# A change to a kernel

A Trainium2 kernel in raw Bass. Each change is traced through the code before it is run; then its result is given, and at the end why.

## The inputs

From the reference program:

~~~python
kernel_name = 'mk_early_fusion_d1_tok_img256_r4_c5a8d3'
~~~

The reference program's inputs, by name, type and shape:

~~~text
x: float32 [4, 64, 128, 64]
txt: float32 [4, 128, 64]
L0_tok_W: float32 [64, 1152]
L0_attn_W_in: float32 [128, 64]
L0_attn_conv_w: float32 [64, 1, 4]
L0_attn_conv_b: float32 [64]
L0_attn_W_bc: float32 [128, 64]
L0_attn_b_bc: float32 [128]
L0_attn_W_lam: float32 [64, 64]
L0_attn_b_lam: float32 [64]
L0_attn_A: float32 [64, 64]
L0_attn_W_out: float32 [64, 64]
L0_ffn_Wq_pk: float32 [64, 512]
L0_ffn_pk_keys: float32 [2, 64, 8, 32]
L0_ffn_Wq: float32 [64, 512]
L0_ffn_keys_table: float32 [32768, 64]
L0_ffn_values_table: float32 [32768, 64]
L0_ffn_Wo: float32 [512, 64]
~~~

## The kernel

This version passes the check below. Parts that the changes do not touch are left out, as marked.

~~~python
from contextlib import ExitStack
import numpy as np
import concourse.bass as bass
from concourse import mybir
F32 = mybir.dt.float32
BF16 = mybir.dt.bfloat16
U32 = mybir.dt.uint32
U16 = mybir.dt.uint16
ALU = mybir.AluOpType
ACT = mybir.ActivationFunctionType
AX = mybir.AxisListType
P = 128
BATCH, CHANNELS, TIME, VARS = 4, 64, 128, 64
PATCH, STRIDE = 16, 8
PATCHES = TIME // STRIDE
FREQS = PATCH // 2 + 1
DIM = 64
TEXT = 128
TOKENS = VARS * PATCHES
LEN = TOKENS + TEXT
TILES = LEN // P
STATE = 64
TAPS = 4
PAIRS = STATE // 2
CHUNKS = 3
CH = LEN // CHUNKS
UNITS = CHUNKS * PAIRS
LAG = 5
# ... lines 29 to 35 stand in the diff
PLACES = [sum(LIMITS[:a]) for a in range(TOP)]
CANDS = sum(LIMITS)
LOWEST = float(np.finfo(np.float32).min)
MASKED = -1e30
LN_EPS = 1e-5
DECAY_EPS = 1e-6
SCAN_EARLY, SCAN_LATE, SCAN_RATE, SCAN_LEAD = 8, 6, 4, 36
DENSE_LEAD, DENSE_LEAST = 10, 4
RANK_EARLY, RANK_LATE, RANK_RATE, RANK_LEAD = 14, 10, 7, 22
DENSE_FROM = 2
DENSE_HEADS = (6, 7)
ALL_TILES = BATCH * TILES
ALL_CHUNKS = BATCH * CHUNKS
ALL_STEPS = 4 * ALL_TILES
AHEAD = 6
SLOTS = 3
# ... lines 52 to 58 left out
CUT = TOP + 0.5
# ... lines 60 to 64 left out
def dense_tile(g):
    return g // 3 >= DENSE_FROM
def dense_head(g, h):
    return dense_tile(g) and h in DENSE_HEADS
def gather_heads(g):
    return tuple(h for h in range(HEADS) if not dense_head(g, h))
def row_groups(g):
    heads = gather_heads(g)
    return [heads[i:i + GROUP] for i in range(0, len(heads), GROUP)]
def rank_pieces(g):
    halves = [(what, half) for what in (MAX_A, FIND_A, REPLACE_A, MAX_B, FIND_B) for half in range(2)]
    pairs = [(what, 0) for what in (PAIR_VALUES, PAIR_ROWS, BEST_A, BEST_B, SHIFT)]
    rows = [(what, k) for k in range(len(row_groups(g))) for what in (COMPARE, ADD_UP)]
# ... lines 78 to 83 stand in the diff
GROUP_AT = {key: i for i, key in enumerate((g, h[0]) for g in range(ALL_TILES) for h in row_groups(g))}
DENSE_UNITS = [(n, d) for n in range(DENSE_FROM, ALL_CHUNKS) for d in range(len(DENSE_HEADS))]
DENSE_TICKS = len(DENSE_UNITS) * KEY_CHUNKS
DENSE_LAG = 2
CHUNK_TICKS = len(DENSE_HEADS) * KEY_CHUNKS
DENSE = []
for _k in range(0, DENSE_TICKS, CHUNK_TICKS):
    DENSE += [None, *range(_k, _k + CHUNK_TICKS)] + [None] * DENSE_LAG
SCAN = []
for _n in range(ALL_CHUNKS):
    SCAN += [_n * PAIRS + _p for _p in range(PAIRS)]
    if _n == 0 or _n % CHUNKS == CHUNKS - 1:
        SCAN += [None] * LAG
SCAN_AT = {u: j for j, u in enumerate(SCAN) if u is not None}
# ... lines 98 to 105 left out
def make_plan():
    plan = [("tok", 0, 0), ("tok", 0, 1), *[("front", 0, k) for k in range(4)], ("keys",)]
# ... lines 108 to 114 left out
    ranks = [(g, piece) for g in range(1, ALL_TILES) for piece in rank_pieces(g)]
    unprepared = []
    for step in range(ALL_STEPS):
# ... lines 118 to 151 left out
        if t < ALL_TILES and t // 3 < outed and (not ranks or ranks[0] > (simmed, (FIND_B, 1))):
# ... lines 153 to 156 left out
        while ranks and len(pieces) < (RANK_EARLY if early else RANK_LATE if late else RANK_RATE):
# ... lines 158 to 160 left out
            if piece[0] >= COMPARE and step < 4 * (t - AHEAD) + 4:
# ... lines 162 to 194 left out
    plan += [("normal", ALL_STEPS - 1), ("finish", ALL_TILES - 1), ("close", ALL_TILES - 1)]
# ... lines 196 to 198 left out
def wide_keys(name, a):
    if name == "keys":
# ... lines 201 to 212 left out
def wide_steps():
    out = ["weff"]
    for name, *a in PLAN:
        out += wide_keys(name, a)
        if name == "step":
            g, pair = divmod(a[0] - 1, 4)
            heads = (2 * pair, 2 * pair + 1)
            gaps = {0: ("score", g, heads[0]), 2: ("turned", g, heads[0]), 3: ("score", g, heads[1]),
                    5: ("turned", g, heads[1])}
            for i, (_, _, _, chores) in enumerate(a[1]):
                out += [gaps[i]] if a[0] and i in gaps else []
                for what, *c in chores:
                    out += wide_keys(what, c)
    return out
def small_steps():
    out = []
    for name, *a in PLAN:
# ... lines 230 to 236 stand in the diff
    out = []
    for name, *a in PLAN:
        chores = [c for period in a[1] for c in period[3]] if name == "step" else [(name, *a)]
        for what, *c in chores:
            if what == "front" and c[1] == 0:
                out += [("in", c[0])]
            elif what == "out" and c[1] == 1:
                out += [("out", c[0])]
    return {key: i for i, key in enumerate(out)}
NORM_AT = norms()
class Count:
    def __init__(self, filled, drained, steps):
        self.filled, self.drained = filled, drained
        self.at = {key: i for i, key in enumerate(steps)}
    def before(self, key):
        return self.at[key]
    def after(self, key):
        return self.at[key] + 1
def program(nc, x, text, text_t, w_tok, dft, w_in, conv_w, conv_b, w_bc, b_bc, w_lam, b_lam, decay, w_out,
            w_qpk, keys, w_q, tables, dense_tables, w_o, ident_d, fold_d, causal_d, out):
    with ExitStack() as ctx:
# ... lines 258 to 261 left out
        def sem(name):
            return ctx.enter_context(nc.semaphore(name))
        wide = ps("wide", [P, 3, 512])
        small = ps("small", [P, 512])
# ... lines 266 to 271 left out
        ident = sb("ident", [P, P])
# ... lines 273 to 296 left out
        place_of = sb("place_of", [P, CANDS, TOP], U16)
# ... lines 298 to 318 left out
        top_v = sb("top_v", [P, 2 * HEADS, TOP])
        top_i = sb("top_i", [P, 2 * HEADS, TOP], U32)
        idx1 = sb("idx1", [P, HEADS, TOP])
        cand = sb("cand", [P, HEADS, CANDS])
        best = sb("best", [P, HEADS, TOP])
        best_at = sb("best_at", [P, HEADS, TOP], U32)
        hot_f = sb("hot_f", [P, GROUP * CANDS * TOP // 2])
        hot_u = hot_f[:].bitcast(U16)
        hot = hot_u.rearrange("p (h c j) -> p h c j", c=CANDS, j=TOP)
        marks = hot_u[:, 0:2 * TOP * KEYS].rearrange("p (s j k) -> p s j k", s=2, k=KEYS)
        cand_i = hot_f[:, 0:HEADS * CANDS].rearrange("p (h c) -> p h c", c=CANDS)
        best_of = sb("best_of", [P, HEADS, TOP], U16)
        cand_of = sb("cand_of", [P, HEADS * CANDS, 2], U16)
        expo = sb("expo", [P, HEADS, TOP])
        zmax = sb("zmax", [P, HEADS])
        zsum = sb("zsum", [P, HEADS])
        zinv = sb("zinv", [P, AHEAD, HEADS])
        row_i = sb("row_i", [P, AHEAD, HEADS * TOP], U32)
        weight = sb("weight", [P, AHEAD, HEADS, TOP])
        apart = sb("apart", [P, 2, 2, KEYS])
        flags = sb("flags", [P, 2, CANDS])
        taken = sb("taken", [P, 2, TOP])
        depth = sb("depth", [P, 2, 2, TOP, 2], U16)
        top_of = sb("top_of", [P, 2, 2, TOP, 2], U16)
        natural = sb("natural", [P, 2, 4, 2, KEYS], BF16)
        rows = sb("rows", [P, SLOTS, TOP, ROW])
        vals = sb("vals", [P, TILES, HEADS, DIM])
        k_nat = sb("k_nat", [P, 2, DIM])
# ... lines 347 to 361 left out
        t_ring = sb("t_ring", [P, TABLE_SLOTS, TABLE_PART, ROW])
        acc_t = sb("acc_t", [P, 2, 2, CH])
        rows_flat = rows[:].rearrange("p h j r -> p (h j r)")
# ... lines 365 to 367 left out
        x2_late = vals[:].rearrange("p t h d -> p (t h d)")[:, 0:64 * VARS].rearrange("p (t v) -> p t v", v=VARS)
# ... lines 369 to 380 left out
        small_use = Count(sem("small_filled"), sem("small_drained"), small_steps())
# ... lines 382 to 400 left out
        carried = sem("carried")
        cy_ready = sem("cy_ready")
        y_summed = sem("y_summed")
        gated = sem("gated")
        h1_copied = sem("h1_copied")
        rank_step = sem("rank_step")
        sims_used = sem("sims_used")
        shifted = sem("shifted")
        expo_ready = sem("expo_ready")
        row_i_ready = sem("row_i_ready")
        weight_ready = sem("weight_ready")
        natural_ready = sem("natural_ready")
# ... lines 413 to 419 stand in the diff
        stored = sem("stored")
        table_in = [sem(f"table_in{i}") for i in range(TABLE_SLOTS)]
        s_ready = sem("s_ready")
        e_ready = sem("e_ready")
        m_ready = sem("m_ready")
        r_ready = sem("r_ready")
        summed = sem("summed")
        acc_copied = sem("acc_copied")
        loads = [
            (ident[:], ident_d), (fold[:], fold_d), (causal[:], causal_d), (wqpk_s, w_qpk), (keys_s, keys),
            (win[:, 0, :], w_in[:, 0:DIM]), (win[:, 1, :], w_in[:, DIM:]), (win[:, 2, :], w_in[:, DIM:]),
            (cw[0:DIM, :], conv_w), (cw[DIM:P, :], conv_w), (cb[0:DIM, :], conv_b), (cb[DIM:P, :], conv_b),
# ... lines 432 to 438 left out
        def plain(eng):
            eng.sem_inc(passed, 1)
# ... lines 441 to 443 left out
        def tile_of(g):
            return slice(g % TILES * P, (g % TILES + 1) * P)
        def pair_at(step):
            return divmod(step, 4)
        def slot(g, h):
            return GATHER_AT[g, h] % SLOTS
        def landed(eng, g, h):
            eng.wait_ge(gathered[slot(g, h)], 16 * TOP * (GATHER_AT[g, h] // SLOTS + 1))
        block = ctx.enter_context(nc.Block())
        @block.sync
        def _(sync):
# ... lines 455 to 458 left out
            def load_half(b, half):
                lo = 64 * half
                place = x_place(b, half)
                if half and b:
                    sync.wait_ge(wide_use.filled, wide_use.after(("tok", b, 0)))
# ... lines 464 to 478 left out
            def store(g):
                b, t = divmod(g, TILES)
                sync.wait_ge(wide_use.drained, wide_use.after(("fin", g)))
                sync.dma_start(out[b, t * P:(t + 1) * P, :], out_s[:]).then_inc(stored, 16)
            def keep_rows(n):
                sync.wait_ge(wide_use.drained, wide_use.after(("in", n, "gates")))
# ... lines 485 to 489 left out
            def spread_rows(ring, landed, which, pair):
                n, p = divmod(2 * pair, PAIRS)
                source = bc_d[n % 2, 2 * which:2 * which + 2].rearrange("l r p f -> (l r) (p f)")
                sync.dma_start(ring[:, pair % 2, :, :], source[:, p * CH:(p + 2) * CH].unsqueeze(1)
                               .broadcast_to([2 * COPIES, DIM // COPIES, 2 * CH])).then_inc(landed[pair % 2], 16)
            kept, b_next, c_next, part_next = [0], [0], [0], [0]
            pairs = ALL_CHUNKS * PAIRS // 2
            def scan_tick(j):
                while b_next[0] < pairs and SCAN_AT[2 * b_next[0]] <= j + 2 and 2 * b_next[0] // PAIRS < kept[0]:
                    pair = b_next[0]
                    sync.wait_ge(bc_stored, 4 * 16 * (2 * pair // PAIRS + 1))
                    ring_free(sync, bu_ready, 2 * pair - 2)
                    spread_rows(b_ring, b_in, 0, pair)
                    b_next[0] += 1
                while c_next[0] < pairs and SCAN_AT[2 * c_next[0]] + 1 <= j:
                    pair = c_next[0]
                    ring_free(sync, cy_ready, 2 * pair - 2)
                    spread_rows(c_ring, c_in, 1, pair)
                    c_next[0] += 1
            def dense_tick(x):
                k = dense_at(x, 0)
                while (k is not None and part_next[0] * TABLE_PART < DENSE_TICKS
# ... lines 512 to 515 left out
                    sync.dma_start(t_ring[:, part % TABLE_SLOTS, :, :],
                                   dense_tables[DENSE_UNITS[unit][1], :, q * TABLE_PART:(q + 1) * TABLE_PART, :]
# ... lines 518 to 542 left out
            for e in PLAN:
                entry(*e)
            sync.wait_ge(stored, 16 * ALL_TILES)
        @block.gpsimd
        def _(pool):
            nc.gpsimd.iota(head_base[:], [[KEYS * KEYS, HEADS]], base=0,
                           channel_multiplier=0).then_inc(pos_ready, 1)
            nc.gpsimd.iota(place, [[1, KEYS]], base=0, channel_multiplier=0).then_inc(pos_ready, 1)
            pool.wait_ge(wide_use.filled, wide_use.after("wcomb"))
            pool.wait_ge(set_up, SETUP_STEPS)
            for g in range(ALL_TILES):
                for heads in row_groups(g):
                    for h in heads:
# ... lines 556 to 562 stand in the diff
                            nc.gpsimd.indirect_dma_start(
                                rows[:, i % SLOTS, j, :], None, tables,
                                bass.IndirectOffsetOnAxis(ap=row_i[:, g % AHEAD, at:at + 1], axis=0),
                            ).then_inc(gathered[i % SLOTS], 16)
        @block.scalar
        def _(act):
            nc.scalar.preload_act_table_set(EXP_AND_LN)
            act.wait_ge(weights_in, 16 * len(loads))
            act.wait_ge(set_up, 2)
            nc.scalar.activation(sp[1], sp[0], ACT.Exp).then_inc(spread, 1)
            act.wait_ge(wide_use.filled, wide_use.after("weff"))
            nc.scalar.copy(w_eff[:].rearrange("p k o -> p (k o)"), wide_flat[:, 0:512]).then_inc(wide_use.drained, 1)
            act.wait_ge(set_up, SETUP_STEPS)
            def full(key):
                act.wait_ge(wide_use.filled, wide_use.after(key))
            def full_small(key):
                act.wait_ge(small_use.filled, small_use.after(key))
            def keys_copy():
                full("wcomb")
                nc.scalar.copy(wcomb[:], wide_flat[0:DIM, 0:1024]).then_inc(wide_use.drained, 1)
# ... lines 583 to 588 left out
            def tok(b, half):
# ... lines 590 to 594 left out
                nc.scalar.copy(dst, src).then_inc(wide_use.drained, 1)
            def front(n, part):
                if part == 1:
                    inverse_root("in", n)
                elif part == 2:
                    full(("in", n, "proj"))
                    nc.scalar.copy(upad[:, TAPS - 1:][:, cols_of(n)], wide[:, 1, 0:CH]).then_inc(u_copied, 1)
                    ring_free(act, gated, n - CHUNKS + 1)
                    nc.scalar.activation(gate[:, cols_of(n)], wide[DIM:P, 0, 0:CH], ACT.Gelu
                                         ).then_inc(wide_use.drained, 1)
                    nc.scalar.preload_act_table_set(EXP_AND_LN)
                elif part == 3:
# ... lines 607 to 610 left out
                    nc.scalar.activation(bc_f[:], wide[:, 0, 0:CH], ACT.Identity, bias=bbc[:]
                                         ).then_inc(wide_use.drained, 1)
# ... lines 613 to 629 left out
            def acc_copy(x):
                k = dense_at(x, DENSE_LAG)
                if k is not None and k % KEY_CHUNKS == KEY_CHUNKS - 1:
                    n, d = DENSE_UNITS[k // KEY_CHUNKS]
                    act.wait_ge(summed, k + 1)
                    if n >= DENSE_FROM + 2:
                        act.wait_ge(small_use.filled,
                                    small_use.after(("kv", 3 * (n - 2) + 2, DENSE_HEADS[d])))
                    nc.scalar.copy(acc_t[:, n % 2, d, :], acc[:, 0:CH]).then_inc(acc_copied, 1)
# ... lines 639 to 651 left out
            def out_of_scan(n, part):
                if part == 2:
# ... lines 654 to 657 left out
                    nc.scalar.copy(h1_t[:, cols_of(n)], h_t[:, cols_of(n)]).then_inc(h1_copied, 1)
            def query(g):
                full(("q", g))
                nc.scalar.mul(q_t[:].rearrange("p a t -> p (a t)"), wide_flat[:, 0:512], DIM ** -0.5)
                if g > 2:
                    act.wait_ge(wide_use.drained, wide_use.after(("fin", g - 3)))
                nc.scalar.copy(res[:, g % 3, :], wide[:, 1, 0:DIM]).then_inc(wide_use.drained, 1)
            def sim(g):
                full(("sim", g))
                ring_free(act, sims_used, g)
                nc.scalar.copy(sims[:].rearrange("p g k -> p (g k)"), wide_flat[:, 0:1024]
                               ).then_inc(wide_use.drained, 1)
            def prepare(g):
# ... lines 671 to 675 left out
                nc.scalar.copy(turned_parts[:, n % 2, :, :, lo:lo + P].rearrange("p d a t -> p (d a) t"),
                               wide_flat[:, 0:8 * P].rearrange("p (a t) -> p a t", t=P)
                               ).then_inc(wide_use.drained, 1)
            def exponentials(g):
                act.wait_ge(shifted, g + 1)
                ring_free(act, weight_ready, g)
                nc.scalar.activation(expo[:], best[:], ACT.Exp).then_inc(expo_ready, 1)
            def exponential_row(g, h):
                n = (g % TILES + 1) * P
                act.wait_ge(max_ready, HEADS * g + h + 1)
                nc.scalar.activation(prob[:, 0:n], wide_flat[:, 0:n], ACT.Exp, bias=nmax[:, h:h + 1],
                                     accum_out=rsum[:, h:h + 1]).then_inc(wide_use.drained, 1)
            def turned_copy(g, h):
                full(("turned", g, h))
                n = (g % TILES + 1) * P
                nc.scalar.copy(prob_t[:, 0:n], wide_flat[:, 0:n]).then_inc(wide_use.drained, 1)
            def weigh(g, h, weighted):
                act.wait_ge(weight_ready, g + 1)
                landed(act, g, h)
                at = slot(g, h)
                for j in range(TOP):
                    last = nc.scalar.mul(rows[:, at, j, :], rows[:, at, j, :], weight[:, g % AHEAD, h, j:j + 1])
# ... lines 698 to 711 stand in the diff
                attending, summing = at > 0, g < ALL_TILES
                old, new = (2 * pair, 2 * pair + 1), (2 * s, 2 * s + 1)
                def gap(i):
                    if attending:
                        if i in (1, 4):
                            exponential_row(tt, old[i // 4])
                        elif i in (2, 5):
                            turned_copy(tt, old[i // 5])
# ... lines 720 to 730 stand in the diff
                            nc.scalar.copy(k_t[:, s, tile_of(g)], small[:, 0:P]).then_inc(small_use.drained, 1)
                for i, (ticks, dense, pieces, chores) in enumerate(periods):
                    for _, x in dense[:1]:
                        acc_copy(x)
                    gap(i)
                    for _, x in dense[:1]:
                        dense_tick(x)
                    for _, x in dense[1:]:
                        acc_copy(x)
                        dense_tick(x)
                    for what, j in ticks:
                        if what == "s":
                            scan_tick(j)
# ... lines 744 to 748 left out
            def finish(g):
                full(("turn", g))
                nc.scalar.copy(o_t[:].rearrange("p c t -> p (c t)"), wide_flat[:, 0:512]).then_inc(wide_use.drained, 1)
            def entry(name, *a):
                if name == "keys":
# ... lines 754 to 779 left out
        def _(dve):
# ... lines 781 to 794 left out
            setting(nc.vector.tensor_scalar(sp[2], sp[1], 2.0, None, ALU.add))
# ... lines 796 to 799 left out
            for k in SERIES[1:]:
                setting(nc.vector.scalar_tensor_tensor(sp[3], sp[3], 1.0 / k, sp[2], ALU.add, ALU.mult))
            setting(nc.vector.scalar_tensor_tensor(sp[3], sp[3], 1.0, sp[1], ALU.add, ALU.mult))
            setting(nc.vector.tensor_scalar(sp[0], raw_a, 0.0, None, ALU.max))
            setting(nc.vector.scalar_tensor_tensor(sp[3], sp[3], 2.0, sp[0], ALU.mult, ALU.add))
# ... lines 805 to 808 left out
            setting(nc.vector.tensor_copy(place_of[:], place[:, 0:CANDS].unsqueeze(2).broadcast_to([P, CANDS, TOP])))
            setting(nc.vector.tensor_copy(key_of[:], place))
            for d in range(2):
                setting(nc.vector.tensor_scalar(depth[:, d, 1, :, :],
                                                place[:, 0:TOP].unsqueeze(2).broadcast_to([P, TOP, 2]),
                                                -1.0, float(TOP), ALU.mult, ALU.add))
            setting(nc.vector.tensor_copy(ident_b[:], ident[:]))
            grid = [KEYS, KEYS, KEYS]
            flat = select[:].rearrange("p c (l i) -> p (c l) i", i=KEYS)
            setting(nc.vector.tensor_copy(flat[0:KEYS, :, :], ident[0:KEYS, 0:KEYS].unsqueeze(1).broadcast_to(grid)))
            setting(nc.vector.tensor_copy(flat[KEYS:P, :, :], ident[KEYS:P, KEYS:P].unsqueeze(2).broadcast_to(grid)))
            assert count[0] == SETUP_STEPS, count
            def full(key):
                dve.wait_ge(wide_use.filled, wide_use.after(key))
            def centre(where, n):
# ... lines 824 to 826 left out
                nc.vector.tensor_tensor(xc, h_t[:, cols_of(n)], wide[0:DIM, 0, 0:CH], ALU.subtract
                                        ).then_inc(wide_use.drained, 1)
                dve.wait_ge(wide_use.drained, wide_use.after((where, n, "mean")))
                nc.vector.tensor_tensor(sq, xc, xc, ALU.mult).then_inc(squared, 1)
            def scale(where, n, dst):
# ... lines 832 to 836 left out
                nc.vector.scalar_tensor_tensor(rr, wide[0:DIM, 0, 0:CH], LN_EPS, rr, ALU.add, ALU.mult
                                               ).then_inc(wide_use.drained, 1)
                dve.wait_ge(wide_use.drained, wide_use.after((where, n, "var")))
                nc.vector.tensor_scalar(rr, rr, -0.5, 1.5, ALU.mult, ALU.add).then_inc(newton, 1)
# ... lines 841 to 844 left out
            def front(n, part):
# ... lines 846 to 850 left out
                elif part == 2:
                    dve.wait_ge(u_copied, n + 1)
                    lo = n % CHUNKS * CH
                    nc.vector.tensor_scalar(u, upad[:, lo:lo + CH], cw[:, 0:1], cb[:, 0:1],
                                            ALU.mult, ALU.add).then_inc(convolved, 1)
                    for k in range(1, TAPS):
                        dve.wait_ge(convolved, TAPS * n + k)
                        nc.vector.scalar_tensor_tensor(u, upad[:, lo + k:lo + k + CH], cw[:, k:k + 1],
                                                       u, ALU.mult, ALU.add).then_inc(convolved, 1)
                else:
                    s = sig[:, n % 2, :]
                    dve.wait_ge(sig_exp, n + 1)
                    nc.vector.tensor_scalar(s, s, 1.0, None, ALU.add).then_inc(sig_step, 1)
# ... lines 864 to 866 left out
                    plain(dve)
            def scan_tick(j):
# ... lines 869 to 890 left out
                if u is not None:
# ... lines 892 to 899 left out
                    nc.vector.tensor_tensor_scan(hs_r[u % 2], lam_r[u % 3], v_r[u % 3], start,
                                                 ALU.mult, ALU.add).then_inc(scanned, 1)
# ... lines 902 to 910 left out
            def out_of_scan(n, part):
                cols = cols_of(n)
                if part == 0:
                    full(("out", n, "y"))
                    nc.vector.tensor_tensor(h_t[:, cols], h_t[:, cols], wide[0:DIM, 0, 0:CH], ALU.add
                                            ).then_inc(wide_use.drained, 1)
# ... lines 917 to 923 left out
            def after(ins):
                ranked[0] += 1
                ins.then_inc(rank_step, 1)
                dve.wait_ge(rank_step, ranked[0])
                plain(dve)
            groups = range(2 * HEADS)
            last_two = slice(DENSE_HEADS[0], DENSE_HEADS[-1] + 1)
            def half_of(k):
                return groups[HEADS * k:HEADS * (k + 1)]
            def max_a(g, k):
                if k == 0:
                    dve.wait_ge(wide_use.drained, wide_use.after(("sim", g)))
                    plain(dve)
# ... lines 937 to 939 left out
            def find_a(g, k):
                if dense_tile(g) and k == 0:
                    by_side = [P, 2, len(DENSE_HEADS), KEYS]
# ... lines 943 to 957 left out
            def find_b(g, k):
                for q in half_of(k):
                    last = nc.vector.max_index(top_i[:, q, 8:16], top_v[:, q, 8:16], sims[:, q, :])
                if k:
                    last.then_inc(sims_used, 1)
                    dve.wait_ge(sims_used, g + 1)
                    plain(dve)
            def pairs(dst, first, second):
                for a in range(5):
                    m, o = LIMITS[a], PLACES[a]
                    nc.vector.tensor_tensor(dst[:, :, o:o + m], second[:, :, 0:m],
                                            first[:, :, a:a + 1].broadcast_to([P, HEADS, m]), ALU.add)
                o = PLACES[5]
                nc.vector.tensor_tensor(
                    dst[:, :, o:o + 6].rearrange("p h (a c) -> p h a c", c=2),
                    second[:, :, 0:2].unsqueeze(2).broadcast_to([P, HEADS, 3, 2]),
                    first[:, :, 5:8].unsqueeze(3).broadcast_to([P, HEADS, 3, 2]), ALU.add)
                return nc.vector.tensor_tensor(dst[:, :, PLACES[8]:], first[:, :, 8:],
                                               second[:, :, 0:1].broadcast_to([P, HEADS, 8]), ALU.add)
            def pair_values(g, k):
                after(nc.vector.scalar_tensor_tensor(
                    idx1[:], top_i[:, HEADS:, :], float(KEYS),
                    head_base[:].unsqueeze(2).broadcast_to([P, HEADS, TOP]), ALU.mult, ALU.add))
# ... lines 981 to 998 left out
            def shift(g, k):
                for h in gather_heads(g):
                    last = nc.vector.max_index(best_at[:, h, 8:16], best[:, h, 8:16], cand[:, h, :])
                if dense_tile(g):
                    for h in DENSE_HEADS:
                        last = nc.vector.match_replace(cand[:, h, :], best[:, h, 8:16], cand[:, h, :], LOWEST)
                after(last)
                nc.vector.tensor_copy(best_of[:], best_at[:])
                ring_free(dve, weight_ready, g)
                after(nc.vector.tensor_copy(zmax[:], best[:, :, 0]))
                nc.vector.tensor_tensor(best[:], best[:], zmax[:].unsqueeze(2).broadcast_to([P, HEADS, TOP]),
                                        ALU.subtract).then_inc(shifted, 1)
            def compare(g, k):
                heads = row_groups(g)[k]
# ... lines 1013 to 1019 stand in the diff
                by_two = hot_u[:, 0:m * CANDS * TOP].rearrange("p (c j e) -> p c j e", j=TOP // 2, e=2)
                after(nc.vector.tensor_tensor(
                    by_two, by_two, cand_of[:, lo * CANDS:(lo + m) * CANDS, :].unsqueeze(2)
                    .broadcast_to([P, m * CANDS, TOP // 2, 2]), ALU.mult))
            def add_up(g, k):
                heads = row_groups(g)[k]
                m, lo = len(heads), heads[0]
                table = hot[:, 0:m, :, :]
                for n, far in ((25, 25), (12, 12), (6, 6), (3, 3), (1, 1), (1, 2)):
                    after(nc.vector.tensor_tensor(table[:, :, 0:n, :], table[:, :, 0:n, :],
                                                  table[:, :, far:far + n, :], ALU.add))
                numbers = row_i[:, g % AHEAD, :].rearrange("p (h j) -> p h j", j=TOP)[:, lo:lo + m, :]
                nc.vector.tensor_tensor(numbers, table[:, :, 0, :], table[:, :, 24, :], ALU.add
                                        ).then_inc(row_i_ready, 1)
                dve.wait_ge(row_i_ready, GROUP_AT[g, lo] + 1)
                plain(dve)
            def counts(g, k):
                d = len(DENSE_HEADS)
                after(nc.vector.tensor_scalar(flags[:], cand[:, last_two, :], LOWEST, None, ALU.is_equal))
                for a in range(5):
                    m, o = LIMITS[a], PLACES[a]
                    nc.vector.tensor_reduce(taken[:, :, a:a + 1], flags[:, :, o:o + m], AX.X, ALU.add)
                two = flags[:, :, PLACES[5]:PLACES[8]].rearrange("p d (a c) -> p d a c", c=2)
                nc.vector.tensor_tensor(taken[:, :, 5:8], two[:, :, :, 0], two[:, :, :, 1], ALU.add)
                after(nc.vector.tensor_copy(taken[:, :, 8:], flags[:, :, PLACES[8]:]))
                nc.vector.tensor_copy(depth[:, :, 0, :, :], taken[:].unsqueeze(3).broadcast_to([P, d, TOP, 2]))
                for i in range(d):
                    last = nc.vector.tensor_copy(
                        top_of[:, i, :, :, :],
                        top_i[:].rearrange("p (s h) j -> p s h j", s=2)[:, :, DENSE_HEADS[i], :].unsqueeze(3)
                        .broadcast_to([P, 2, TOP, 2]))
# ... lines 1051 to 1060 left out
            def mark(g, d):
                flat = marks[:].rearrange("p s j (k e) -> p (s j) k e", e=2)
                grid = [P, 2 * TOP, KEYS // 2, 2]
# ... lines 1064 to 1069 left out
            def rank_sums(g, d):
                for n in (8, 4, 2):
                    after(nc.vector.tensor_tensor(marks[:, :, 0:n, :], marks[:, :, 0:n, :], marks[:, :, n:2 * n, :],
                                                  ALU.add))
                last = nc.vector.tensor_tensor(natural[:, d, 3, :, :], marks[:, :, 0, :], marks[:, :, 1, :], ALU.add)
                if d:
                    last.then_inc(natural_ready, 1)
                    dve.wait_ge(natural_ready, g - 3 * DENSE_FROM + 1)
                    plain(dve)
                else:
                    after(last)
            def softmax(g, k):
                dve.wait_ge(expo_ready, g + 1)
                after(nc.vector.tensor_reduce(zsum[:], expo[:], AX.X, ALU.add))
                after(nc.vector.reciprocal(zinv[:, g % AHEAD, :], zsum[:]))
                nc.vector.tensor_tensor(weight[:, g % AHEAD, :, :], expo[:],
                                        zinv[:, g % AHEAD, :].unsqueeze(2).broadcast_to([P, HEADS, TOP]), ALU.mult
                                        ).then_inc(weight_ready, 1)
            RANK_PIECES = (max_a, find_a, replace_a, max_b, find_b, pair_values, pair_rows, best_a, best_b, shift, compare,
                           add_up, counts, parts, mark, rank_sums, softmax)
# ... lines 1090 to 1103 stand in the diff
                                        negate=True).then_inc(max_ready, 1)
            def normal(at):
                g, pair = pair_at(at)
                two = slice(2 * pair, 2 * pair + 2)
                dve.wait_ge(small_use.filled, small_use.after(("o", g, pair)))
                if pair == 0 and g:
                    full(("turn", g - 1))
                nc.vector.reciprocal(rinv[:, two], rsum[:, two]).then_inc(o_inv, 1)
                dve.wait_ge(o_inv, at + 1)
                nc.vector.tensor_tensor(o_n[:, two, :], small[:, P:2 * P].rearrange("p (h d) -> p h d", d=DIM),
                                        rinv[:, two].unsqueeze(2).broadcast_to([P, 2, DIM]), ALU.mult
                                        ).then_inc(small_use.drained, 1)
            def step(at, periods):
                g, s = pair_at(at)
                tt, pair = pair_at(at - 1)
                attending, summing = at > 0, g < ALL_TILES
                old, new = (2 * pair, 2 * pair + 1), (2 * s, 2 * s + 1)
# ... lines 1121 to 1136 stand in the diff
                full(("fin", g))
                ring_free(dve, stored, 16 * g)
                nc.vector.tensor_tensor(out_s[:], res[:, g % 3, :], wide[:, 0, 0:DIM], ALU.add
                                        ).then_inc(wide_use.drained, 1)
            def entry(name, *a):
                if name == "front":
                    front(*a)
                elif name == "ticks":
                    scan_ticks(a[0])
                elif name == "out":
                    out_of_scan(*a)
                elif name == "rank":
                    rank([(a[0], piece) for piece in a[1]])
# ... lines 1150 to 1158 left out
        def _(pe):
            pe.wait_ge(fourier_in, 16 * 2)
            for o in range(DIM):
                for late in range(2):
                    dst = wide_flat[CHANNELS * late:CHANNELS * late + CHANNELS, 0:512]
                    mm = nc.tensor.matmul(dst.rearrange("p (k o) -> p k o", o=DIM)[:, :, o], w18[:, o, :],
                                          dft_s[:, STRIDE * late:STRIDE * late + STRIDE], start=True, stop=True)
            mm.then_inc(wide_use.filled, 1)
            pe.wait_ge(weights_in, 16 * len(loads))
            pe.wait_ge(set_up, SETUP_STEPS)
            def free_wide(key):
                pe.wait_ge(wide_use.drained, wide_use.before(key))
                plain(pe)
            def free_small(key):
                if small_use.before(key):
                    pe.wait_ge(small_use.drained, small_use.before(key))
                plain(pe)
            def fold_keys():
                free_wide("wcomb")
                for q in range(2 * HEADS):
                    mm = nc.tensor.matmul(wide_flat[0:DIM, q * KEYS:(q + 1) * KEYS], wqpk_s[:, q, :],
                                          keys_s[:, q, :], start=True, stop=True)
                mm.then_inc(wide_use.filled, 1)
            def project(bank, parts, lhs, rhs):
                return nc.tensor.matmul(wide[parts, bank, 0:CH], lhs, rhs, start=True, stop=True)
            def mean_of(where, n):
                free_wide((where, n, "mean"))
                project(0, slice(0, DIM), mean_w, h_t[:, cols_of(n)]).then_inc(wide_use.filled, 1)
            def variance_of(where, n):
                pe.wait_ge(squared, NORM_AT[where, n] + 1)
                free_wide((where, n, "var"))
                project(0, slice(0, DIM), mean_w, sq).then_inc(wide_use.filled, 1)
            def tok(b, half):
                pe.wait_ge(x_in[half], (32 + 16 * half) * (b + 1))
                free_wide(("tok", b, half))
                for k in range(STRIDE):
                    mm = nc.tensor.matmul(wide[0:DIM, 0, :], w_eff[:, k, :], x_place(b, half)[:, k:64:STRIDE, :],
                                          start=(k == 0), stop=(k == STRIDE - 1))
                mm.then_inc(wide_use.filled, 1)
            def front(n, part):
# ... lines 1199 to 1205 left out
                elif part == 2:
# ... lines 1207 to 1209 left out
                    project(1, slice(0, P), win[:, 1:3, :], x_c[:, cols]).then_inc(wide_use.filled, 1)
                else:
# ... lines 1212 to 1214 left out
                    project(1, slice(0, P), wlam[:], u_t[0:DIM, n % 2, :]).then_inc(wide_use.filled, 1)
# ... lines 1216 to 1224 left out
            def spread_scores(x):
                done = dense_at(x, 1)
                if done is not None:
# ... lines 1228 to 1231 left out
                    if c == 0:
                        ring_free(pe, acc_copied, unit)
                    pe.wait_ge(e_ready, done + 1)
                    plain(pe)
# ... lines 1236 to 1239 left out
                if k is not None:
                    unit, c = divmod(k, KEY_CHUNKS)
                    n, d = DENSE_UNITS[unit]
                    ring_free(pe, e_ready, k)
                    plain(pe)
# ... lines 1245 to 1250 left out
            def spread_ranks(x):
                k = dense_at(x, -1)
                if k is not None:
                    unit, c = divmod(k, KEY_CHUNKS)
                    n, d = DENSE_UNITS[unit]
                    if c == 0 and d == 0:
                        pe.wait_ge(wide_use.drained, wide_use.after(("prepare", 3 * n + 2)))
# ... lines 1258 to 1260 left out
            def out_of_scan(n, part):
                if part == 0:
                    pe.wait_ge(gated, n + 1)
                    free_wide(("out", n, "y"))
                    project(0, slice(0, DIM), wout, gy).then_inc(wide_use.filled, 1)
# ... lines 1266 to 1269 left out
            def query(g):
# ... lines 1271 to 1277 left out
                nc.tensor.transpose(wide[:, 1, 0:DIM], h1_t[:, tile_of(g)], ident[DIM:P, DIM:P]
                                    ).then_inc(wide_use.filled, 1)
            def sim(g):
                pe.wait_ge(normed, NORM_AT["out", g // 3] + 1)
                free_wide(("sim", g))
                for n in range(2):
                    mm = nc.tensor.matmul(wide[:, n, :], xn_t[:, tile_of(g)],
                                          wcomb[:, n * 512:(n + 1) * 512], start=True, stop=True)
                mm.then_inc(wide_use.filled, 1)
            def prepare(g):
                pe.wait_ge(natural_ready, (g - 3 * DENSE_FROM) + 1)
                free_wide(("prepare", g))
                for i in range(8):
                    mm = nc.tensor.matmul(wide_flat[:, i * P:(i + 1) * P],
                                          natural[:, i // 4, i % 4, :, :].rearrange("p s k -> p (s k)"), ident_b[:],
                                          start=True, stop=True)
                mm.then_inc(wide_use.filled, 1)
            def scores(g, h):
                hp, half = h // 2, DIM * (h % 2)
                free_wide(("score", g, h))
                n = (g % TILES + 1) * P
                for lo in range(0, n, 512):
                    hi = min(lo + 512, n)
                    mm = nc.tensor.matmul(wide_flat[:, lo:hi], q_t[half:half + DIM, hp, :],
                                          k_t[half:half + DIM, hp, lo:hi], start=True, stop=(hi < n))
                nc.tensor.matmul(wide_flat[:, n - P:n], ident[:], causal[:], start=False, stop=True
                                 ).then_inc(wide_use.filled, 1)
            def turned(g, h):
                free_wide(("turned", g, h))
                for j in range(g % TILES + 1):
                    mm = nc.tensor.transpose(wide_flat[:, j * P:(j + 1) * P], prob[:, j * P:(j + 1) * P], ident[:])
                mm.then_inc(wide_use.filled, 1)
            def attend(g, h):
                pe.wait_ge(wide_use.drained, wide_use.after(("turned", g, h)))
                t = g % TILES
                for j in range(t + 1):
                    mm = nc.tensor.matmul(small[:, P + h % 2 * DIM:P + (h % 2 + 1) * DIM],
                                          prob_t[:, j * P:(j + 1) * P],
# ... lines 1316 to 1334 stand in the diff
                attending, summing = at > 0, g < ALL_TILES
                old, new = (2 * pair, 2 * pair + 1), (2 * s, 2 * s + 1)
                def gap(i):
                    if attending:
                        if i == 0:
                            pe.wait_ge(small_use.drained, small_use.after(("keys", tt, pair)))
                            scores(tt, old[0])
                        elif i == 2:
                            turned(tt, old[0])
# ... lines 1344 to 1353 stand in the diff
                        elif i == 8:
# ... lines 1355 to 1365 stand in the diff
                for i, (ticks, dense, pieces, chores) in enumerate(periods):
                    for what, j in ticks:
                        if what == "s":
                            scan_tick(j)
                    for _, x in dense[:1]:
                        spread_scores(x)
                    gap(i)
                    for _, x in dense[:1]:
                        spread_ranks(x)
                    for _, x in dense[1:]:
                        spread_scores(x)
                        spread_ranks(x)
                    for c in chores:
                        entry(*c)
            def finish(g):
                pe.wait_ge(small_use.drained, small_use.after(("o", g, 3)))
                free_wide(("turn", g))
                for c in range(HEADS // 2):
                    mm = nc.tensor.transpose(wide_flat[:, c * P:(c + 1) * P],
                                             o_n[:].rearrange("p h d -> p (h d)")[:, c * P:(c + 1) * P], ident[:])
                mm.then_inc(wide_use.filled, 1)
            def close(g):
                free_wide(("fin", g))
                for c in range(HEADS // 2):
                    mm = nc.tensor.matmul(wide_flat[:, 0:DIM], o_t[:, c, :], wo[:, c, :], start=(c == 0),
                                          stop=(c == HEADS // 2 - 1))
                mm.then_inc(wide_use.filled, 1)
            def entry(name, *a):
                if name == "keys":
# ... lines 1395 to 1425 left out
def kernel(**inputs):
# ... lines 1427 to 1432 left out
    arrays = {
# ... lines 1434 to 1448 left out
        "keys": a["L0_ffn_pk_keys"].transpose(3, 0, 2, 1).reshape(KEYDIM, 2 * HEADS, KEYS),
        "w_q": a["L0_ffn_Wq"],
        "tables": tables,
        "dense_tables": tables.reshape(HEADS, KEY_CHUNKS, P, ROW)[list(DENSE_HEADS)].transpose(0, 2, 1, 3),
# ... lines 1453 to 1465 left out
~~~

## The check

Each version is built for the chip and then run in the instruction-level simulator with its race detector on. The run must end, and the outputs must be finite and agree with the reference within bounds. A version can fail by a data race, a semaphore race, a deadlock, NaN or inf, wrong values, a read of memory that it has not written, or a refusal by the build. The simulator fills memory that was never written with NaN and refuses most reads of bytes that still belong to an earlier tile.

## Change 1, to the kernel above

~~~diff
--- before.py
+++ after.py
@@ -29,7 +29,7 @@
 HEADS = 8
 KEYS = 64
 TOP = 16
-FOLDED = TOP // 2
+FOLDS = (8, 4, 2)
 KEYDIM = 32
 ROW = 2 * DIM
 LIMITS = [TOP // (a + 1) for a in range(TOP)]
@@ -78,6 +78,8 @@
     dense = [(COUNTS, 0), (PARTS, 0)] + [(what, d) for d in range(2) for what in (MARK, RANKS)]
     return halves + pairs + rows + (dense if dense_tile(g) else []) + [(SOFTMAX, 0)]
 GATHERS = [(g, h) for g in range(ALL_TILES) for h in gather_heads(g)]
+KEYS_OF = [(g, s) for g in range(ALL_TILES) for s in range(HEADS // 2)]
+KEYS_AT = {key: i for i, key in enumerate(KEYS_OF)}
 GATHER_AT = {key: i for i, key in enumerate(GATHERS)}
 EVEN_AT = {key: i for i, key in enumerate(key for key in GATHERS if key[1] % 2 == 0)}
 ODD_AT = {key: i for i, key in enumerate(key for key in GATHERS if key[1] % 2)}
@@ -230,7 +232,8 @@
         if name == "step":
             g, s = divmod(a[0], 4)
             summing = g < ALL_TILES
-            out += [("kv", g, 2 * s), ("kv", g, 2 * s + 1), ("keys", g, s)] if summing else []
+            if summing:
+                out += [("kv", g, h) for h in (2 * s, 2 * s + 1) if dense_head(g, h)] + [("keys", g, s)]
             out += [("o", *divmod(a[0] - 1, 4))] if a[0] else []
     return out
 def norms():
@@ -413,7 +416,8 @@
         gathered = [sem(f"gathered{i}") for i in range(SLOTS)]
         weighted_even = sem("weighted_even")
         weighted_odd = sem("weighted_odd")
-        halved = sem("halved")
+        folding = sem("folding")
+        folded = sem("folded")
         max_ready = sem("max_ready")
         o_inv = sem("o_inv")
         o_normed = sem("o_normed")
@@ -556,7 +560,7 @@
                         i = GATHER_AT[g, h]
                         pool.wait_ge(row_i_ready, GROUP_AT[g, heads[0]] + 1)
                         if i >= SLOTS:
-                            pool.wait_ge(small_use.filled, small_use.after(("kv", *GATHERS[i - SLOTS])))
+                            pool.wait_ge(folded, i - SLOTS + 1)
                         plain(pool)
                         for j in range(TOP):
                             at = h * TOP + j
@@ -698,14 +702,10 @@
                 last.then_inc(weighted, 1)
             def row_copy(g, h):
                 full_small(("kv", g, h))
-                if dense_head(g, h):
-                    act.wait_ge(weight_ready, g + 1)
-                    z = zinv[:, g % AHEAD, h:h + 1]
-                    nc.scalar.mul(vals[:, g % TILES, h, :], small[:, DIM:ROW], z)
-                    nc.scalar.mul(k_nat[:, h % 2, :], small[:, 0:DIM], z).then_inc(small_use.drained, 1)
-                else:
-                    nc.scalar.copy(vals[:, g % TILES, h, :], small[:, DIM:ROW])
-                    nc.scalar.copy(k_nat[:, h % 2, :], small[:, 0:DIM]).then_inc(small_use.drained, 1)
+                act.wait_ge(weight_ready, g + 1)
+                z = zinv[:, g % AHEAD, h:h + 1]
+                nc.scalar.mul(vals[:, g % TILES, h, :], small[:, DIM:ROW], z)
+                nc.scalar.mul(k_nat[:, h % 2, :], small[:, 0:DIM], z).then_inc(small_use.drained, 1)
             def step(at, periods):
                 g, s = pair_at(at)
                 tt, pair = pair_at(at - 1)
@@ -720,11 +720,11 @@
                     if summing:
                         if i == 0 and not dense_head(g, new[0]):
                             weigh(g, new[0], weighted_even)
-                        elif i == 3:
+                        elif i == 3 and dense_head(g, new[0]):
                             row_copy(g, new[0])
                         if i == 3 and not dense_head(g, new[1]):
                             weigh(g, new[1], weighted_odd)
-                        elif i == 6:
+                        elif i == 6 and dense_head(g, new[1]):
                             row_copy(g, new[1])
                         elif i == 7:
                             full_small(("keys", g, s))
@@ -1013,7 +1013,7 @@
                 m, lo = len(heads), heads[0]
                 shape = [P, m, CANDS, TOP]
                 if k == 0 and g >= AHEAD:
-                    dve.wait_ge(small_use.drained, small_use.after(("kv", g - AHEAD, HEADS - 1)))
+                    dve.wait_ge(small_use.filled, small_use.after(("keys", g - AHEAD, HEADS // 2 - 1)))
                 after(nc.vector.tensor_tensor(
                     hot[:, 0:m, :, :], best_of[:, lo:lo + m, :].unsqueeze(2).broadcast_to(shape),
                     place_of[:].unsqueeze(1).broadcast_to(shape), ALU.is_equal))
@@ -1090,14 +1090,28 @@
             def rank(pieces):
                 for g, (what, k) in pieces:
                     RANK_PIECES[what](g, k)
-            def halve(g, h):
-                at = slot(g, h)
-                if h % 2:
+            def fold_rows(g, h, n):
+                at, i = slot(g, h), GATHER_AT[g, h]
+                if n < FOLDS[0]:
+                    dve.wait_ge(folding, len(FOLDS) * i + FOLDS.index(n))
+                elif h % 2:
                     dve.wait_ge(weighted_odd, ODD_AT[g, h] + 1)
                 else:
                     dve.wait_ge(weighted_even, EVEN_AT[g, h] + 1)
-                nc.vector.tensor_tensor(rows[:, at, 0:FOLDED, :], rows[:, at, 0:FOLDED, :],
-                                        rows[:, at, FOLDED:TOP, :], ALU.add).then_inc(halved, 1)
+                plain(dve)
+                nc.vector.tensor_tensor(rows[:, at, 0:n, :], rows[:, at, 0:n, :], rows[:, at, n:2 * n, :], ALU.add
+                                        ).then_inc(folding, 1)
+            def last_rows(g, h):
+                at, i = slot(g, h), GATHER_AT[g, h]
+                if KEYS_AT[g, h // 2]:
+                    dve.wait_ge(small_use.filled, small_use.after(("keys", *KEYS_OF[KEYS_AT[g, h // 2] - 1])))
+                if g >= TILES:
+                    dve.wait_ge(small_use.filled, small_use.after(("o", g // TILES * TILES - 1, h // 2)))
+                dve.wait_ge(folding, len(FOLDS) * (i + 1))
+                plain(dve)
+                nc.vector.tensor_tensor(k_nat[:, h % 2, :], rows[:, at, 0, 0:DIM], rows[:, at, 1, 0:DIM], ALU.add)
+                nc.vector.tensor_tensor(vals[:, g % TILES, h, :], rows[:, at, 0, DIM:], rows[:, at, 1, DIM:], ALU.add
+                                        ).then_inc(folded, 1)
             def row_max(g, h):
                 full(("score", g, h))
                 nc.vector.tensor_reduce(nmax[:, h:h + 1], wide_flat[:, 0:(g % TILES + 1) * P], AX.X, ALU.max,
@@ -1121,16 +1135,20 @@
                 def gap(i):
                     if i == 0 and at > 1:
                         normal(at - 2)
-                    elif i == 1 and summing and not dense_head(g, new[0]):
-                        halve(g, new[0])
-                    elif i == 4 and summing and not dense_head(g, new[1]):
-                        halve(g, new[1])
+                    elif i in (1, 2, 3) and summing and not dense_head(g, new[0]):
+                        fold_rows(g, new[0], FOLDS[i - 1])
+                    elif i in (4, 5, 6) and summing and not dense_head(g, new[1]):
+                        fold_rows(g, new[1], FOLDS[i - 4])
+                def gap_end(i):
+                    if attending and i in (0, 3):
+                        row_max(tt, old[i // 3])
+                    if summing and i in (3, 6) and not dense_head(g, new[i // 6]):
+                        last_rows(g, new[i // 6])
                 for i, (ticks, _, pieces, chores) in enumerate(periods):
                     scan_ticks(ticks)
                     gap(i)
                     rank(pieces)
-                    if attending and i in (0, 3):
-                        row_max(tt, old[i // 3])
+                    gap_end(i)
                     for c in chores:
                         entry(*c)
             def close(g):
@@ -1316,19 +1334,11 @@
                                           vals[:, j, h, :], start=(j == 0), stop=(j == t))
                 return mm
             def row_sum(g, h):
-                if dense_head(g, h):
-                    n, d = g // 3, h - DENSE_HEADS[0]
-                    pe.wait_ge(acc_copied, DENSE_UNITS.index((n, d)) + 1)
-                    free_small(("kv", g, h))
-                    nc.tensor.transpose(small[:, 0:ROW], acc_t[:, n % 2, d, g % 3 * P:(g % 3 + 1) * P], ident[:]
-                                        ).then_inc(small_use.filled, 1)
-                    return
-                pe.wait_ge(halved, GATHER_AT[g, h] + 1)
+                n, d = g // 3, h - DENSE_HEADS[0]
+                pe.wait_ge(acc_copied, DENSE_UNITS.index((n, d)) + 1)
                 free_small(("kv", g, h))
-                for j in range(FOLDED):
-                    mm = nc.tensor.matmul(small[:, 0:ROW], ident[:], rows[:, slot(g, h), j, :], start=(j == 0),
-                                          stop=(j == FOLDED - 1))
-                mm.then_inc(small_use.filled, 1)
+                nc.tensor.transpose(small[:, 0:ROW], acc_t[:, n % 2, d, g % 3 * P:(g % 3 + 1) * P], ident[:]
+                                    ).then_inc(small_use.filled, 1)
             def step(at, periods):
                 g, s = pair_at(at)
                 tt, pair = pair_at(at - 1)
@@ -1344,10 +1354,8 @@
                         elif i == 3:
                             scores(tt, old[1])
                         elif i == 4:
-                            if summing:
-                                pe.wait_ge(small_use.drained, small_use.after(("kv", g, new[0])))
-                            else:
-                                free_small(("o", tt, pair))
+                            free_small(("kv", g, new[1]) if summing and dense_head(g, new[0]) else
+                                       ("keys", g, s) if summing else ("o", tt, pair))
                             attend(tt, old[0])
                         elif i == 5:
                             turned(tt, old[1])
@@ -1355,11 +1363,13 @@
                             free_small(("o", tt, pair))
                             attend(tt, old[1]).then_inc(small_use.filled, 1)
                     if summing:
-                        if i == 2:
+                        if i == 2 and dense_head(g, new[0]):
                             row_sum(g, new[0])
-                        elif i == 6:
+                        elif i == 6 and dense_head(g, new[1]):
                             row_sum(g, new[1])
                         elif i == 7:
+                            if not dense_head(g, new[1]):
+                                pe.wait_ge(folded, GATHER_AT[g, new[1]] + 1)
                             free_small(("keys", g, s))
                             nc.tensor.transpose(small[:, 0:P], k_nat[:].rearrange("p h d -> p (h d)"), ident[:]
                                                 ).then_inc(small_use.filled, 1)
~~~

### Trace

1. The diff, hunk by hunk.
- `FOLDED` becomes `FOLDS = (8, 4, 2)`. `KEYS_OF` and `KEYS_AT` are added.
- `small_steps` keeps `kv` entries for dense heads only.
- Semaphore `halved` is replaced by `folding` and `folded`.
- The pool slot wait changes from `kv` filled to `folded`.
- ACT `row_copy` now serves dense heads only (`vals`, `k_nat`).
- The `compare` guard changes from `kv` drained to `keys` filled (`row_i`, and behind it `weight`, `zinv`).
- DVE `halve` becomes `fold_rows` and `last_rows`, which write `rows`, `k_nat` and `vals`. `gap_end` is added.
- PE `row_sum` is dense only. The wait at gap 4 changes, and gap 7 waits for `folded`.

2. Arithmetic of the fold. n=8 gives rows 0:8 += 8:16, n=4 gives 0:4 += 4:8, and n=2 gives 0:2 += 2:4. `last_rows` adds row 0 and row 1. All 16 rows enter once. Columns 0:DIM go to `k_nat` and DIM: to `vals`, as the PSUM copies did. The identity matmul carried no scale, so nothing is lost. Values close.

3. Do the `folding` counts match? Gather i waits for `3*i+1` before n=4 and `3*i+2` before n=2, and `last_rows` waits for `3*(i+1)`. Head `new[0]` folds at gaps 1, 2, 3 and finishes in `gap_end(3)`. Head `new[1]` folds at 4, 5, 6 and finishes in `gap_end(6)`.
- Step 0: i=0 takes the count to 3, then i=1 takes it to 6.
- Tile 6 (dense): heads 0 to 5, then tile 7 head 0. Its `GATHER_AT` value is the next integer (48+6=54), since `GATHERS` skips heads 6 and 7 and so does the step.
- Last: 228 gathers, count 684.

Each DVE read-after-write has a semaphore wait. The Trainium skill (VectorE, DRAIN section) says program order alone does not make that safe; here the waits do. Between the two instructions of `last_rows` the outputs are disjoint and both only read `rows`.

4. Does one `folded` increment cover the earlier `k_nat` write? It sits on the second of two DVE instructions. The skill's queue pages call the VectorE queue strict FIFO. The printed `find_b` relies on the same shape, with eight `max_index` and one increment on the last. The second instruction here cannot finish ahead of the first.

5. Slot reuse in `rows`. Pool waits `folded >= i - SLOTS + 1`; for i=3 that is 1, so gather 0 is done with. `last_rows` is the last reader of slot i%3. ACT's in-place scaling precedes it through `weighted_even` and `weighted_odd`: even heads use the even index, odd heads the odd one. Closed by `pool.wait_ge(folded, i - SLOTS + 1)`.

6. `k_nat`: can DVE overwrite what PE is transposing? `last_rows(g,h)` waits for the previous `keys` fill. For (0,1) pair 0 there is none and the guard skips it. For tile 7 head 0 the previous entry is (6,3), whose halves ACT wrote; PE transposed them only after `free_small(("keys", g, s))`, which counts both `kv` drains. In the other direction, ACT writes `k_nat` for (6,6) after `full_small(("kv", 6, 6))`, and PE issued that fill after keys(6,2), which itself waited for `folded` of (6,5). In non-dense pairs gap 7 waits for `folded` of `new[1]`, which covers `new[0]` too. Dense heads 6 and 7 are one whole pair, so mixed pairs never arise.

7. `vals`: TILES is 1152/128 = 9. Tile 9 head h reuses index 0. The last reader is `attend(8,h)`, in step 33+h//2, ending with the `o` fill. `last_rows(9,h)` runs in step 36+h//2 and waits `after(("o", 8, h//2))`. For g=35 the wait is on o(26, ·), long past. The first read of `vals[:, g%9, h]` comes in the next step, after PE has passed the gap 7 wait. `x2_late` aliases `vals`: ACT's `tok` copy follows PE's tok reads, and `weigh` follows on ACT, so DVE inherits that order. The lines choosing `x_place` for later batches are left out; no finding rests on them.

8. PSUM bank `small`. In a dense pair PE issues kv0 (gap 2), kv1 (gap 6), keys (7), o (8), matching `small_steps`. In a non-dense pair it issues keys, then o. At gap 4 `attend(old[0])` writes columns P:P + DIM.
- Non-dense: `before(keys(g,s))` ends with o(at-2), drained by DVE `normal(at-2)` at its gap 0. At step 1 the value is 1, which is keys(0,0).
- Dense: `before(kv new[1])` equals after kv new[0], the same count as the old wait.
- Last step: `("o", tt, pair)`, as before.

No ACT or DVE read of this bank overlaps a PE write. The start flag of the keys transpose clears bits, but the first attend group has already ended and its data stays, as the PSUM page says.

9. Can different increments meet a `small_use.drained` wait? ACT and DVE both increment it. Every fill waits for all earlier drains, so only one drain is outstanding at a time. `filled`, `folding` and `folded` each have one incrementing engine. Closed.

10. `compare` guard: `row_i[:, g%6]` is read by gathers of tile g-6. keys(g-6,3) filled implies folded for every gathered head: directly for (g-6,7) if not dense, and through keys(g-6,2) if dense. `weight` is read by ACT before `weighted_*`, which DVE waited for. `zinv` is read by dense `row_copy` before the kv drains that PE awaited. `softmax` comes after `compare` in `rank_pieces`. The printed condition `step < 4 * (t - AHEAD) + 4` points to compare being placed from the step after that keys fill, though its body is left out.

11. Deadlock? Within step at, ACT gap 0 `weigh(new[0])` needs gather i, which needs `folded` of i-3, from an earlier step. DVE gap 1 needs that weigh. ACT gap 1 needs `row_max` from DVE period 0, which precedes the fold. ACT gap 3 `weigh(new[1])` needs gather i+1 and so folded i-2, also an earlier step. DVE `gap_end(3)` does `row_max(old[1])` first, then waits on an earlier keys fill. PE gap 7 waits for DVE's `gap_end(6)`, which needs only ACT gap 3. PE gap 8 needs ACT's keys copy at gap 7. No cycle appears.

12. Removed waits. ACT lost `full_small(kv)` for gathered heads. Its `prob_t` writes follow `full(("turned", ...))`, which PE issues after the previous attend; its `k_t` copy has `full_small(keys)`. `acc_copy` still looks up kv for tile 3(n-2)+2 >= 8 and head 6 or 7, and those keys still exist. Keys in unprinted lines cannot be tested.

13. Operands are fp32 SBUF tensors starting at partition 0, with shapes [P,n,128] and [P,64], legal for VectorE. There is no new SBUF allocation and one more semaphore.

14. No fault was found. The riskiest access is DVE's new write of `vals` across batches, closed by the wait on `("o", g // TILES * TILES - 1, h // 2)`; next is `k_nat`, closed by the previous-keys wait. What remains is risk in unprinted lines. The forecast is a pass.

Verdict before the run: it passes the check (chance of passing: 88 in 100).

### Result

The version passed the check. It also gave the right result on a Trainium2 chip.

## Why change 1 passed

A near version failed with a data race:

~~~text
PsumBankConflict: PSUM bank conflict (core 0): Activation READ(small) and the earlier PE WRITE(small) both use PSUM bank 3, partitions 0-31, and nothing orders them: the earlier instruction is PE instruction #1483 and engine Activation is only synchronized with PE instructions through #1472.
Prior Instruction I-51479 :  PE Matmult out=[dt.float32@small_set+128:[[512, 128], [1, 64]]] in=[dt.float32@vals_set+3328:[[4608, 128], [1, 64]], dt.float32@prob_t_set+768:[[1152, 128], [1, 128]]] start_tensor_calc=False stop_tensor_calc=True tile_size=(128, 128) tile_position=(0, 0) 
[cut]
~~~

From that version to this one:

~~~diff
--- before.py
+++ after.py
@@ -1355,5 +1355,5 @@
                             scores(tt, old[1])
                         elif i == 4:
-                            free_small(("kv", g, new[0]) if summing and dense_head(g, new[0]) else
+                            free_small(("kv", g, new[1]) if summing and dense_head(g, new[0]) else
                                        ("keys", g, s) if summing else ("o", tt, pair))
                             attend(tt, old[0])
~~~

The easiest place to break was PE's gap 4 in a dense step. `row_sum(g, new[0])` has filled `small` at gap 2, and ACT's `row_copy` reads it. `attend(tt, old[0])` then writes the same bank.

`free_small(key)` waits for `before(key)`, the number of entries ahead of that key. With `("kv", g, new[1])` that equals `after(("kv", g, new[0]))`, so ACT's drain is included. This matches the removed `small_use.after(("kv", g, new[0]))`.

The near version used `("kv", g, new[0])`, one count lower, which leaves that drain out. Its message fits. The PE output starts at `small`+128, and `prob_t`+768 gives j = 6. `vals`+3328 = 6·512 + 4·64 gives tile 6, head 4. With start False and stop True this is the last matmul of `attend(6, 4)`, in the step whose new heads are 6 and 7, the first dense pair. The ACT instruction is cut off; it is likely `row_copy(6, 6)`.

Columns 0:128 and 128:192 are disjoint but share one bank. The rule that two engines need an order per bank and quadrant comes from the Trainium skill's PSUM page and the message. In non-dense steps no `kv` is filled, and `("keys", g, s)` covers the previous `o` drain.

The trace in hindsight. The forecast was right. Step 8 decided it: "`before(kv new[1])` equals after kv new[0], the same count as the old wait" is exactly the line the near version lacks. Steps 5, 6, 7 and 10 close the other moved reads.

Step 11 is false in "which needs only ACT gap 3": `last_rows` at `gap_end(6)` also waits for the previous `keys` fill and, for g >= 9, for an `o` fill of tile g // 9 * 9 - 1. Both fills belong to earlier steps, so no cycle follows.

Step 10 leaned on a condition whose body is left out, and steps 7 and 12 left `x_place` and unseen keys open. The pass settles these for the check. Step 14 ranked `vals` riskiest; the near run shows `small` at gap 4 broke.

To carry over. When entries are removed from an ordered fill/drain list and an `after(key)` wait becomes a `before(key)` wait, recount which drain the new key includes in each kind of step, above all where PE writes other columns of a PSUM bank that ACT is still reading.
